# A change to a kernel

A Trainium2 kernel in Tile for eight cores. Each change is traced through the code before it is run; then its result is given, and at the end why.

## The inputs

From the reference program:

~~~python
kernel_name = 'mk_macaron_d1_jaxref_r8_4e8ae1'
~~~

The reference program's inputs, by name, type and shape, before any split over the cores:

~~~text
L0_attn_x: bfloat16 [4, 512, 128]
L0_attn_in_proj_w: bfloat16 [512, 128]
L0_attn_conv_w: bfloat16 [256, 1, 4]
L0_attn_conv_b: bfloat16 [256]
L0_attn_x_proj_w: bfloat16 [40, 256]
L0_attn_dt_proj_w: bfloat16 [256, 8]
L0_attn_dt_proj_b: bfloat16 [256]
L0_attn_A_log: bfloat16 [256, 16]
L0_attn_D: bfloat16 [256]
L0_attn_out_proj_w: bfloat16 [128, 256]
L0_ffn_gate_w: bfloat16 [8, 128]
L0_ffn_w1: bfloat16 [8, 512, 128]
L0_ffn_w2: bfloat16 [8, 128, 512]
L0_ffn_w3: bfloat16 [8, 512, 128]
~~~

## The kernel

This version passes the check below.

~~~python
from itertools import zip_longest
from concourse import mybir
import concourse.bass as bass
F32 = mybir.dt.float32
BF = mybir.dt.bfloat16
I32 = mybir.dt.int32
U32 = mybir.dt.uint32
AF = mybir.ActivationFunctionType
OP = mybir.AluOpType
AX = mybir.AxisListType
ET = mybir.EngineType
ALL8 = [list(range(8))]
def input_shard_spec():
    quarter = ("core_b", "hbm")
    return {
        "L0_attn_x": ("core_a", quarter, None),
        "L0_attn_A_log": (quarter, None),
        "L0_attn_dt_proj_w": (quarter, None),
        "L0_attn_dt_proj_b": (quarter,),
        "L0_attn_D": (quarter,),
    }
def weave(*gens):
    for _ in zip_longest(*gens):
        pass
def run(gen):
    for _ in gen:
        pass
def kernel(tc, ins, outs):
    nc = tc.nc
    ins = {k: v[(slice(None),) * len(v.shape)] for k, v in ins.items()}
    with tc.sbuf_pool(name="w", bufs=1) as wp, tc.sbuf_pool(name="a", bufs=1) as ap, \
            tc.sbuf_pool(name="d", bufs=3) as dp, tc.psum_pool(name="ps", bufs=1) as ps:
        with tc.manual_schedule(engines={ET.PE, ET.Activation, ET.DVE, ET.SP}):
            body(tc, nc, ins, outs, wp, ap, dp, ps)
def body(tc, nc, ins, outs, wp, ap, dp, ps):
    V, S, G, T = nc.vector, nc.scalar, nc.gpsimd, nc.tensor
    def pbank(tag="h", bufs=4, dt=F32, shape=(128, 512)):
        return ps.tile(list(shape), dt, name="ps_" + tag, tag=tag, bufs=bufs)
    def mbank(dt=F32, shape=(128, 512)):
        return pbank(tag="m", bufs=1, dt=dt, shape=shape)
    def ybank(shape=(128, 512)):
        return pbank(tag="y", bufs=1, shape=shape)
    def abank(shape=(128, 512)):
        return pbank(tag="acc", bufs=2, shape=shape)
    pool_ops = []
    def abank_bf(shape):
        return pbank(tag="acc", bufs=2, dt=BF, shape=shape)
    x_bf = ap.tile([128, 2, 128], BF, name="x_bf")
    gw = wp.tile([8, 128], BF, name="gw")
    w1T = wp.tile([128, 1, 4096], BF, name="w1T")
    w3T = wp.tile([128, 1, 4096], BF, name="w3T")
    w2T = wp.tile([128, 4, 1024], BF, name="w2T")
    w1f = ins["L0_ffn_w1"].rearrange("e f h -> (e f) h")
    w3f = ins["L0_ffn_w3"].rearrange("e f h -> (e f) h")
    w2f = ins["L0_ffn_w2"].rearrange("e h f -> (e h) f")
    alog = wp.tile([64, 16], BF, name="alog")
    ipn = wp.tile([128, 4, 128], BF, name="ipn")
    opn = wp.tile([128, 256], BF, name="opn")
    xpn = wp.tile([40, 256], BF, name="xpn")
    dtw = wp.tile([64, 8], BF, name="dtw")
    cw = wp.tile([128, 2, 4], BF, name="cw")
    vec = wp.tile([128, 2], BF, name="vec")
    vq = wp.tile([64, 2], BF, name="vq")
    def ld1(dst, src, a, b):
        nc.sync.dma_start_transpose(out=dst[:, :, a * 512:b * 512], in_=src[a * 512:b * 512])
    def ld2(a, b):
        nc.sync.dma_start_transpose(out=w2T[:, :, a * 128:b * 128], in_=w2f[a * 128:b * 128])
    nc.sync.dma_start(out=x_bf[:], in_=ins["L0_attn_x"].rearrange("b p c -> p b c"))
    nc.scalar.dma_start(out=gw[:], in_=ins["L0_ffn_gate_w"])
    S.preload_act_table_set("natural_log_exp_and_others")
    def loads():
        for d_, s_ in ((alog[:], ins["L0_attn_A_log"]), (ipn[:], ins["L0_attn_in_proj_w"].rearrange("(c p) h -> p c h", p=128)),
                       (cw[:], ins["L0_attn_conv_w"].rearrange("(c p) o k -> p c (o k)", p=128)),
                       (dtw[:], ins["L0_attn_dt_proj_w"]),
                       (xpn[:], ins["L0_attn_x_proj_w"]),
                       (opn[:], ins["L0_attn_out_proj_w"]),
                       (vec[:], ins["L0_attn_conv_b"].rearrange("(c p) -> p c", p=128)),
                       (vq[:, 0:1], ins["L0_attn_dt_proj_b"].rearrange("(p o) -> p o", o=1)),
                       (vq[:, 1:2], ins["L0_attn_D"].rearrange("(p o) -> p o", o=1))):
            nc.gpsimd.dma_start(out=d_, in_=s_)
        for a, b in ((0, 2), (2, 5), (5, 8)):
            ld1(w1T, w1f, a, b)
            ld1(w3T, w3f, a, b)
            ld2(a, b)
    hot = wp.tile([128, 512], BF, name="hot")
    V.memset(hot[:], 0.0)
    eps_t = wp.tile([128, 1], F32, name="eps_t")
    V.memset(eps_t[:], 1e-5)
    ones = wp.tile([128, 1], BF, name="ones")
    V.memset(ones[:], 1.0)
    onesf = wp.tile([128, 1], F32, name="onesf")
    V.memset(onesf[:], 1.0)
    pid_v = V.partition_id()
    g4 = V.snap((pid_v // 4) * 4)
    half = V.snap((pid_v // 2) % 2)
    oth = V.snap(1 - half)
    vhs = (half, oth)
    sub = V.snap((pid_v % 2) * 64)
    sbo = V.snap(64 - sub)
    subs = (sub, sbo)
    blocks = [[V.snap(hv * 128 + sv) for sv in subs] for hv in vhs]
    def x_own(j):
        return x_bf[:, j, :]
    idb = wp.tile([128, 128], BF, name="idb")
    idf = wp.tile([128, 128], F32, name="idf")
    G.affine_select(out=idf[:], in_=onesf[:].broadcast_to([128, 128]), compare_op=OP.is_equal, fill=0.0, base=0,
                    pattern=[[-1, 128]], channel_multiplier=1)
    V.tensor_copy(idb[:], idf[:])
    iota8 = wp.tile([128, 8], F32, name="iota8")
    G.iota(iota8[:], pattern=[[1, 8]], base=0, channel_multiplier=0, allow_small_or_imprecise_dtypes=True)
    def warm(src, n):
        wpst = ybank()
        for _ in range(n):
            T.matmul(wpst[:, 0:src.free_size()], hot[:, 0:128], src, start=True, stop=True)
    loads()
    def g_stats(xt, js, mv):
        st = dp.tile([128, 2, 6], F32, name="st", tag="st")
        for j in js:
            V.bn_stats(st[:, j, :], xt(j))
        yield
        for j in js:
            V.bn_aggr(mv[:, j, :], st[:, j, :])
        yield
    def g_rstd_dve(mv, r, js):
        jl = slice(js[0], js[-1] + 1)
        n = len(js)
        v = dp.tile([128, n, 1], F32, name="v", tag="v")
        V.tensor_scalar(v[:], mv[:, jl, 1:2], 1e-5, None, OP.add)
        yield
        yb = dp.tile([128, n, 1], I32, name="yb", tag="yb")
        V.tensor_scalar(yb[:], v[:].bitcast(I32), 1, None, OP.logical_shift_right)
        yield
        yi = dp.tile([128, n, 1], I32, name="yi", tag="yi")
        V.tensor_scalar(yi[:], yb[:], -1.0, 1597463007.0, OP.mult, OP.add)
        yield
        y = yi[:].bitcast(F32)
        for it in range(2):
            t1 = dp.tile([128, n, 1], F32, name="t1", tag="t1")
            V.scalar_tensor_tensor(t1[:], y, -0.5, y, OP.mult, OP.mult)
            yield
            t2 = dp.tile([128, n, 1], F32, name="t2", tag="t2")
            V.tensor_tensor(t2[:], t1[:], v[:], OP.mult)
            yield
            yn = r[:, jl, :] if it == 1 else dp.tile([128, n, 1], F32, name="yn", tag="yn")[:]
            V.scalar_tensor_tensor(yn, t2[:], 1.5, y, OP.add, OP.mult)
            y = yn
            yield
    def rstd_act(mv, r, js):
        jl = slice(js[0], js[-1] + 1)
        lv = dp.tile([128, len(js), 1], F32, name="lv", tag="lv")
        S.activation(lv[:], mv[:, jl, 1:2], AF.Ln, bias=eps_t[:])
        S.activation(r[:, jl, :], lv[:], AF.Exp, scale=-0.5)
    def apply_ln(out, xt, mv, r, j):
        V.tensor_scalar(out[:, j, :], xt(j), mv[:, j, 0:1], r[:, j, :], OP.subtract, OP.mult)
    class F:
        pass
    def ffn_state():
        f = F()
        f.mv = ap.tile([128, 2, 2], F32, name="mv", tag="mv", bufs=2)
        f.r = ap.tile([128, 2, 1], F32, name="r", tag="r", bufs=2)
        f.xn = ap.tile([128, 2, 128], F32, name="xn", tag="xn", bufs=2)
        f.xnT = ap.tile([128, 2, 128], BF, name="xnT", tag="xnT", bufs=2)
        f.xnTf = ap.tile([128, 2, 128], F32, name="xnTf", tag="xnTf", bufs=2)
        f.wt = ap.tile([128, 2, 8], BF, name="wt", tag="wt", bufs=2)
        return f
    def transp(f, js, gap):
        pt = mbank(shape=(128, 2, 128))
        for j in js:
            T.transpose(pt[:, j, :], f.xn[:, j, :], idf[:])
        for j in js:
            V.tensor_copy(f.xnT[:, j, :], pt[:, j, :])
        jl = slice(js[0], js[-1] + 1)
        V.tensor_copy(f.xnTf[:, jl, :], pt[:, jl, :])
        warm(hot[:, 0:128], gap)
    def g_gate(f, js):
        n = len(js)
        jl = slice(js[0], js[-1] + 1)
        sp = mbank(shape=(128, n, 8))
        for k, j in enumerate(js):
            T.matmul(sp[:, k, :], f.xnTf[:, j, :], gT[:], start=True, stop=True)
        def tl(name, shape, dt=F32):
            return dp.tile([128] + list(shape), dt, name=name, tag="g_" + name, bufs=2)
        s = sp
        yield
        top = tl("top", (n, 8))
        idx = tl("idx", (n, 8), U32)
        for k in range(n):
            V.max(top[:, k, :], s[:, k, :])
        yield
        for k in range(n):
            V.max_index(idx[:, k, :], top[:, k, :], s[:, k, :])
        SH = [128, n, 2, 8]
        tk = top[:, :, 0:2].unsqueeze(3).broadcast_to(SH)
        d = tl("d", (n, 2, 8))
        V.tensor_tensor(d[:], tk, top[:].unsqueeze(2).broadcast_to(SH), OP.subtract)
        yield
        ab = tl("ab", (n, 8))
        V.scalar_tensor_tensor(ab[:], top[:], -1.0, top[:], OP.mult, OP.max)
        th = tl("th", (n, 2, 8))
        S.activation(th[:], d[:], AF.Tanh, scale=0.5)
        yield
        idxf = tl("idxf", (n, 2))
        V.tensor_copy(idxf[:], idx[:, :, 0:2])
        fac = tl("fac", (n, 2, 8))
        V.tensor_tensor(fac[:], tk, ab[:].unsqueeze(2).broadcast_to(SH), OP.max)
        yield
        oh = tl("oh", (n, 2, 8))
        V.tensor_tensor(oh[:], iota8[:].unsqueeze(1).unsqueeze(1).broadcast_to(SH),
                        idxf[:].unsqueeze(3).broadcast_to(SH), OP.is_equal)
        keep = tl("keep", (n, 2, 8))
        V.scalar_tensor_tensor(keep[:], fac[:], 0.02, d[:], OP.mult, OP.is_ge)
        yield
        den = tl("den", (n, 2, 8))
        V.tensor_scalar(den[:], th[:], 1.0, -0.5, OP.add, OP.mult)
        V.memset(keep[:, :, 1, 0:1], 0.0)
        yield
        V.reciprocal(den[:], den[:])
        num = tl("num", (n, 2, 8))
        V.scalar_tensor_tensor(num[:], th[:], 1.0, keep[:], OP.subtract, OP.mult)
        yield
        ee = tl("ee", (n, 2, 8))
        V.tensor_tensor(ee[:], num[:], den[:], OP.mult)
        yield
        ssum = tl("ssum", (n, 2))
        V.tensor_reduce(ssum[:], ee[:], AX.X, OP.add)
        yield
        V.reciprocal(ssum[:], ssum[:])
        yield
        wk = tl("wk", (n, 2, 8))
        V.tensor_tensor(wk[:], oh[:], ssum[:].unsqueeze(3).broadcast_to(SH), OP.mult)
        yield
        V.tensor_tensor(f.wt[:, jl, :], wk[:, :, 0, :], wk[:, :, 1, :], OP.add)
        yield
    def unit_h1(f, e, j):
        h1 = pbank()
        for c in range(4):
            T.matmul(h1[:, c * 128:(c + 1) * 128], w1T[:, 0, e * 512 + c * 128:e * 512 + (c + 1) * 128],
                     f.xnT[:, j, :], start=True, stop=True)
        s1 = ap.tile([128, 512], BF, name="s1", tag="s1", bufs=16)
        S.activation(s1[:], h1[:], AF.Silu)
        return s1
    def unit_h3(e, rhs, s1, mode):
        h3 = pbank()
        for c in range(4):
            T.matmul(h3[:, c * 128:(c + 1) * 128], w3T[:, 0, e * 512 + c * 128:e * 512 + (c + 1) * 128],
                     rhs, start=True, stop=True)
        hh = ap.tile([128, 512], BF, name="hh", tag="hh", bufs=8)
        if mode != "D":
            t3 = dp.tile([128, 512], BF, name="t3", tag="t3", bufs=4)
            S.copy(t3[:], h3[:])
            if mode == "P":
                pool_ops.append(G.tensor_tensor(hh[:], t3[:], s1[:], OP.mult))
            else:
                V.tensor_tensor(hh[:], t3[:], s1[:], OP.mult)
        else:
            V.tensor_tensor(hh[:], h3[:], s1[:], OP.mult)
        return hh
    def unit_y(e, hh, y, start, stop):
        for c in range(4):
            T.matmul(y, hh[:, c * 128:(c + 1) * 128], w2T[:, c, e * 128:(e + 1) * 128],
                     start=start and c == 0, stop=stop and c == 3)
    idb4 = idb[:].unsqueeze(1).broadcast_to([128, 4, 128])
    vecf = wp.tile([128, 2], F32, name="vecf")
    vqf = wp.tile([64, 2], F32, name="vqf")
    cwo = wp.tile([128, 2, 4], BF, name="cwo")
    wcn = wp.tile([128, 2, 4, 128], BF, name="wcn")
    ipz = wp.tile([128, 1, 128], BF, name="ipz")
    idbr = wp.tile([128, 128], BF, name="idbr")
    xpp = wp.tile([40, 2, 2, 64], BF, name="xpp")
    wc = wp.tile([128, 2, 4, 128], BF, name="wc")
    wz = wp.tile([128, 64], BF, name="wz")
    opT = wp.tile([64, 4, 128], BF, name="opT")
    xpT = wp.tile([128, 2, 32], BF, name="xpT")
    wB = wp.tile([128, 2, 8, 16], BF, name="wB")
    wC = wp.tile([128, 2, 8, 16], BF, name="wC")
    dtwT = wp.tile([8, 64], BF, name="dtwT")
    wdt = wp.tile([128, 2, 64], BF, name="wdt")
    dD = wp.tile([64, 64], BF, name="dD")
    def g_prep():
        for a in range(2):
            V.tensor_copy(idbr[:, 64 * a:64 * a + 64], idb[:, bass.ds(subs[a], 64)])
        for c in range(2):
            V.tensor_copy(cwo[:, c:c + 1, :], cw[:, bass.ds(vhs[c], 1), :])
        yield
        for c in range(2):
            V.tensor_tensor(wcn[:, c], ipn[:, bass.ds(vhs[c], 1), :].broadcast_to([128, 4, 128]),
                            cwo[:, c, :].unsqueeze(2).broadcast_to([128, 4, 128]), OP.mult)
            warm(hot[:], 2)
            tp = pbank(shape=(128, 4, 128))
            for k in range(4):
                T.matmul(tp[:, k], wcn[:, c, k, :], idbr[:], start=True, stop=True)
            S.copy(wc[:, c], tp[:])
            yield
        V.tensor_copy(ipz[:], ipn[:, bass.ds(half + 2, 1), :])
        for c in range(2):
            for a in range(2):
                V.tensor_copy(xpp[:, c, a, :], xpn[:, bass.ds(blocks[c][a], 64)])
        warm(hot[:], 4)
        tz = pbank(shape=(128, 66))
        T.matmul(tz[:, 0:64], ipz[:, 0, :], idbr[:, 0:64], start=True, stop=True)
        T.matmul(tz[:, 64:66], idbr[:], vec[:], start=True, stop=True)
        tp = pbank(dt=BF, shape=(128, 512))
        T.transpose(tp[:8, 0:64], dtw[:], idb[:64, :64])
        for c in range(2):
            T.transpose(tp[:, 64 + c * 40:104 + c * 40], xpp[:, c].rearrange("p a f -> p (a f)"), idb[:40, :40])
        V.tensor_copy(wz[:], tz[:, 0:64])
        for c in range(2):
            V.tensor_copy(vecf[:, c:c + 1], tz[:, bass.ds(vhs[c] + 64, 1)])
        warm(hot[:], 4)
        V.tensor_copy(dtwT[:], tp[:8, 0:64])
        V.tensor_copy(xpT[:], tp[:, 64:144].rearrange("p (c f) -> p c f", c=2)[:, :, 8:40])
        yield
        wps2 = pbank(shape=(128, 2, 64))
        for c in range(2):
            T.matmul(wps2[:, c, :], xpp[0:8, c].rearrange("p a f -> p (a f)"), dtwT[:], start=True, stop=True)
        V.tensor_copy(wdt[:], wps2[:])
        V.tensor_copy(wB[:], xpT[:, :, 0:16].unsqueeze(2).broadcast_to([128, 2, 8, 16]))
        V.tensor_copy(wC[:], xpT[:, :, 16:32].unsqueeze(2).broadcast_to([128, 2, 8, 16]))
        V.tensor_copy(vqf[:], vq[:])
        yield
        tq = pbank(dt=BF, shape=(64, 4, 128))
        for r in range(4):
            T.transpose(tq[:, r], opn[:, r * 64:(r + 1) * 64], idb[:])
        V.tensor_copy(opT[:], tq[:])
        V.tensor_scalar(dD[:], idb[:64, :64], vqf[:, 1:2], None, OP.mult)
        warm(hot[:], 5)
        yield
    f = ffn_state()
    An = wp.tile([64, 16], F32, name="An")
    gT = wp.tile([128, 8], F32, name="gT")
    gps = mbank(dt=BF, shape=(128, 8))
    Ab = wp.tile([64, 16], BF, name="Ab")
    warm(hot[:], 5)
    T.transpose(gps[:], gw[:], idb[:8, :8])
    warm(hot[:], 3)
    for j in range(2):
        run(g_stats(x_own, (j,), f.mv))
        if j:
            V.tensor_copy(gT[:], gps[:])
        rstd_act(f.mv, f.r, (j,))
    S.activation(An[:], alog[:], AF.Exp)
    S.preload_act_table_set("silu_and_others")
    for j in range(2):
        apply_ln(f.xn, x_own, f.mv, f.r, j)
    transp(f, (0, 1), 2)
    V.tensor_scalar(Ab[:], An[:], -1.0, None, OP.mult)
    R = wp.tile([64, 8, 8, 16], BF, name="R")
    RA = wp.tile([64, 8, 8, 16], BF, name="RA")
    E0 = wp.tile([128, 120], BF, name="E0")
    ygs = [ap.tile([64, 8, 128], BF, name="ygs%d" % j) for j in range(2)]
    def select(dst, src):
        G.affine_select(out=dst[:].rearrange("p i a s -> p (i a) s"), in_=src, compare_op=OP.is_equal, fill=0.0,
                        base=0, pattern=[[-1, 64], [0, 16]], channel_multiplier=1)
    def consts_a():
        select(R, ones[:64].unsqueeze(1).broadcast_to([64, 64, 16]))
    def consts_b():
        select(RA, Ab[:].unsqueeze(1).broadcast_to([64, 64, 16]))
    def consts_c():
        G.affine_select(out=E0[:], in_=ones[:].broadcast_to([128, 120]), compare_op=OP.is_ge, fill=0.0, base=16 * 56,
                        pattern=[[-16, 120]], channel_multiplier=1)
        G.affine_select(out=E0[:], in_=E0[:], compare_op=OP.is_ge, fill=0.0, base=15 - 16 * 56,
                        pattern=[[16, 120]], channel_multiplier=-1)
        for j in range(2):
            G.memset(ygs[j][:], 0.0)
    consts_a()
    def g_ffn(f, js, resid, out, order, modes, side_steps, batched, early=0, mid=None, on_done=None, lag=3):
        xs = ap.tile([128, 2, 8, 128], BF, name="xs", tag="xs")
        ready = set()
        st = {"gate": False, "n": 0}
        def g_scale_x(j, q):
            wps = pbank(shape=(128, 4, 128))
            for k in range(4):
                T.matmul(wps[:, k, :], f.wt[:, j, 4 * q + k:4 * q + k + 1].broadcast_to([128, 128]), idb[:],
                         start=True, stop=True)
            V.tensor_tensor(xs[:, j, 4 * q:4 * q + 4, :], wps[:], f.xnT[:, j:j + 1, :].broadcast_to([128, 4, 128]), OP.mult)
            ready.add((j, q))
            yield
        def g_chain():
            yield from g_gate(f, js)
            st["gate"] = True
            yield
            for j in js:
                for q in range(2):
                    if (j, q) not in batched:
                        yield from g_scale_x(j, q)
            if mid is not None:
                while st["n"] < 10:
                    yield
                yield from mid
        chain = g_chain()
        sides = [chain]
        s1, tick, todo = {}, 0, []
        ybanks, ycount = {}, {}
        accs, left = {}, {j: sum(4 if (j, q) in batched else 16 for q in range(2)) for j in js}
        full = dict(left)
        outq = []
        def step_side(n):
            for _ in range(n):
                if sides and next(sides[0], "end") == "end":
                    sides.pop(0)
        def acc_mm(j, a, b):
            if j not in accs:
                accs[j] = abank((128, 128))
            T.matmul(accs[j][:], a, b, start=left[j] == full[j], stop=left[j] == 1)
            left[j] -= 1
            if left[j] == 0:
                V.tensor_tensor(out[:, j, :], accs[j][:], resid(j), OP.add)
                outq.append(j)
                if on_done is not None:
                    sides.append(on_done(j, st))
        def do_y(e, j, hh):
            key = (j, e // 4)
            if key not in batched:
                for c in range(4):
                    acc_mm(j, hh[:, c * 128:(c + 1) * 128], w2T[:, c, e * 128:(e + 1) * 128])
                return
            if key not in ybanks:
                ybanks[key] = ybank((128, 4, 128)) if len(ybanks) % 2 == 0 else mbank(shape=(128, 4, 128))
            unit_y(e, hh, ybanks[key][:, e % 4], True, True)
            ycount[key] = ycount.get(key, 0) + 1
            if ycount[key] == 4:
                todo.append((tick + 1, lambda: do_scale(key)))
        def do_scale(key):
            j, q = key
            while not st["gate"]:
                next(chain)
            sc = ap.tile([128, 4, 128], BF, name="sc", tag="sc", bufs=3)
            V.tensor_tensor(sc[:], ybanks[key][:], f.wt[:, j, 4 * q:4 * q + 4].unsqueeze(2).broadcast_to([128, 4, 128]), OP.mult)
            todo.append((tick + 2, lambda: do_acc(j, sc)))
        def do_acc(j, sc):
            for k in range(4):
                acc_mm(j, idb[:], sc[:, k, :])
        def service():
            for it in sorted([i for i in todo if i[0] <= tick], key=lambda i: i[0]):
                todo.remove(it)
                it[1]()
        for kind, unit in order:
            if kind == "h":
                s1[unit] = unit_h1(f, *unit)
                if st["n"] == 0:
                    step_side(early)
                    yield None
                continue
            tick += 1
            if kind == "g":
                e, j = unit
                mode = modes[st["n"]]
                st["n"] += 1
                rhs = f.xnT[:, j, :]
                if (j, e // 4) not in batched:
                    while (j, e // 4) not in ready:
                        next(chain)
                    rhs = xs[:, j, e, :]
                hh = unit_h3(e, rhs, s1[e, j], mode)
                todo.append((tick + (lag + 2 if mode == "P" else lag), lambda e=e, j=j, hh=hh: do_y(e, j, hh)))
            service()
            step_side(side_steps)
            yield None
            while outq:
                yield outq.pop(0)
        while todo:
            tick += 1
            service()
            for g_ in list(sides):
                if next(g_, "end") == "end":
                    sides.remove(g_)
            while outq:
                yield outq.pop(0)
        st["n"] = 99
        while sides:
            for g_ in list(sides):
                if next(g_, "end") == "end":
                    sides.remove(g_)
    x1 = ap.tile([128, 2, 128], F32, name="x1")
    def ahead(units, look):
        o = [("h", u_) for u_ in units[:look]]
        for n, u_ in enumerate(units):
            if n + look < len(units):
                o.append(("h", units[n + look]))
            o.append(("g", u_))
        return o
    U = [(0, 0), (1, 0), (0, 1), (1, 1), (2, 0), (3, 0), (4, 0), (2, 1), (3, 1), (5, 0), (6, 0), (7, 0),
         (4, 1), (5, 1), (6, 1), (7, 1)]
    order1 = ahead(U[:4], 4)
    for a, b in ((4, 9), (9, 16)):
        order1 += [("h", U[a]), ("h", U[a + 1]), ("w", 0), ("h", U[a + 2]), ("w", 0), ("h", U[a + 3])]
        order1 += ahead(U[a:b], 4)[4:]
    xn2 = ap.tile([128, 2, 128], BF, name="xn2")
    mine = ap.tile([128, 2, 128], BF, name="mine")
    every = ap.tile([128, 2, 8, 128], BF, name="every")
    mv2 = ap.tile([128, 2, 2], F32, name="mv2")
    r2 = ap.tile([128, 2, 1], F32, name="r2")
    def exchange(dst, src, after=None):
        with tc.collective(replica_groups=ALL8, shared_outs=[dst], sems=1) as cc:
            n_ = cc.remote_dma_broadcast_einops(dst, src, remote_sem=cc.sems[0], repeat="R p f -> S p R f")
            cc.wait_inc(cc.sems[0], n_, acquire=[dst])
            if after is not None:
                after()
    def g_ln2(j, st):
        while st["n"] < 16:
            yield
        if j == 0:
            S.preload_act_table_set("natural_log_exp_and_others")
        yield from g_stats(lambda q: x1[:, q, :], (j,), mv2)
        rstd_act(mv2, r2, (j,))
        if j == 1:
            S.preload_act_table_set("silu_and_others")
        yield
        yield
        apply_ln(xn2, lambda q: x1[:, q, :], mv2, r2, j)
        warm(hot[:], 3)
        yield
        pt2 = pbank(dt=BF, shape=(128, 128))
        T.transpose(pt2[:], xn2[:, j, :], idb[:])
        V.tensor_copy(mine[:, j], pt2[:])
        yield
        exchange(every[:, j], mine[:, j, :])
        if j == 1:
            consts_b()
            consts_c()
        yield
    u = [ap.tile([128, 2, 512], BF, name="u%d" % j) for j in range(2)]
    sz = [ap.tile([64, 512], BF, name="sz%d" % j) for j in range(2)]
    dt_ = [ap.tile([64, 512], BF, name="dt%d" % j) for j in range(2)]
    dtu = [ap.tile([64, 512], BF, name="dtu%d" % j) for j in range(2)]
    Br = [ap.tile([128, 512], BF, name="Br%d" % j) for j in range(2)]
    Cr = [ap.tile([128, 512], BF, name="Cr%d" % j) for j in range(2)]
    x2 = ap.tile([128, 2, 128], F32, name="x2")
    x3 = ap.tile([128, 2, 128], BF, name="x3")
    yall = [ap.tile([64, 8, 128], BF, name="yall%d" % j) for j in range(2)]
    yo = [ap.tile([64, 4, 128], BF, name="yo%d" % j) for j in range(2)]
    yps = {}
    def conv(J, c):
        up = pbank()
        xj = every[:, J].rearrange("p r t -> p (r t)")
        for k in (3, 2, 1, 0):
            T.matmul(up[:, 3 - k:512], wc[:, c, k, :], xj[:, bass.ds(col0, 509 + k)], start=(k == 3), stop=(k == 0))
        S.activation(u[J][:, c, :], up[:], AF.Silu, bias=vecf[:, c:c + 1])
    def gate_z(J):
        zp = pbank(shape=(64, 512))
        T.matmul(zp[:], wz[:], every[:, J].rearrange("p r t -> p (r t)")[:, bass.ds(col0, 512)], start=True, stop=True)
        S.activation(sz[J][:], zp[:], AF.Silu)
    banks = {}
    def pre_proj(J):
        bk = (pbank(shape=(64, 512)), pbank(), (ybank, mbank)[J](shape=(128, 512)))
        banks[J] = bk
        for q, w_ in enumerate((wdt, wB, wC)):
            for c in range(2):
                wq = w_[:, c] if q == 0 else w_[:, c].rearrange("p a b -> p (a b)")
                T.matmul(bk[q][:], wq, u[J][:, c, :], start=(c == 0), stop=(c == 1))
        S.activation(dt_[J][:], bk[0][:], AF.Softplus, bias=vqf[:, 0:1])
    def pre_rest(J):
        V.tensor_copy(Br[J][:], banks[J][1][:])
        if J == 0:
            V.tensor_tensor(dtu[J][:], dt_[J][:], u[J][0:64, 0, :], OP.mult)
        V.tensor_copy(Cr[J][:], banks[J][2][:])
        if J == 1:
            V.tensor_tensor(dtu[J][:], dt_[J][:], u[J][0:64, 0, :], OP.mult)
    def yp_start(J):
        yps[J] = abank((64, 512))
        T.matmul(yps[J][:], dD[:], u[J][0:64, 0, :], start=True, stop=False)
    dBs, hss, dAs, pend, nmm = {}, {}, {}, [], {0: 0, 1: 0}
    ON_POOL = (1, 4, 9, 12, 14)
    def front(k):
        J, i = k // 8, k % 8
        p1, p2 = pbank(), pbank()
        for p_, w_, x_ in ((p1, RA, dt_), (p2, R, dtu)):
            T.matmul(p_[:], w_[:, i].rearrange("p a b -> p (a b)"), x_[J][:], start=True, stop=True)
        dAs[k] = dp.tile([128, 512], F32, name="dA", tag="dA", bufs=8)
        dBs[k] = dp.tile([128, 512], BF, name="dB", tag="dB", bufs=8)
        S.activation(dAs[k][:], p1[:], AF.Exp)
        if k < 2:
            V.tensor_tensor(dBs[k][:], p2[:], Br[J][:], OP.mult)
        else:
            dx = dp.tile([128, 512], BF, name="dx", tag="dx", bufs=6)
            S.copy(dx[:], p2[:])
            G.tensor_tensor(dBs[k][:], dx[:], Br[J][:], OP.mult)
    def hc(k, slot):
        hC = dp.tile([128, 512], BF, name="hC", tag="hC", bufs=6)
        eng, lag = (G, 3) if k in ON_POOL else (V, 1)
        eng.tensor_tensor(hC[:], hss[k][:], Cr[k // 8][:], OP.mult)
        pend.append((slot + lag, k, hC))
    def e0(it):
        pend.remove(it)
        J, i = it[1] // 8, it[1] % 8
        if J not in yps:
            yp_start(J)
        nmm[J] += 1
        T.matmul(yps[J][:], E0[:, 56 - 8 * i:120 - 8 * i], it[2][:], start=False, stop=(nmm[J] == 8))
    def g_back(k, slot):
        hss[k] = dp.tile([128, 512], BF, name="hs", tag="hs", bufs=6)
        V.tensor_tensor_scan(hss[k][:], dAs[k][:], dBs[k][:], 0.0, OP.mult, OP.add)
        yield
        if k % 8:
            hc(k - 1, slot)
            yield
        if k % 8 == 7:
            hc(k, slot)
            for it in [q for q in pend if q[1] // 8 == k // 8]:
                e0(it)
        for it in [q for q in pend if q[0] <= slot]:
            e0(it)
    def finish_half(J):
        assert nmm[J] == 8
        V.tensor_tensor(ygs[J][:, bass.ds(g4, 4), :], yps[J][:].rearrange("p (h t) -> p h t", h=4),
                        sz[J][:].rearrange("p (h t) -> p h t", h=4), OP.mult)
        with tc.collective(replica_groups=ALL8, shared_outs=[yall[J][:]], sems=1) as cc:
            n_ = cc.remote_dma_broadcast_einops(yall[J][:], ygs[J][:], remote_sem=cc.sems[0], rearrange="R p S f -> S p R f")
            cc.wait_inc(cc.sems[0], n_, acquire=[yall[J][:]])
    f2 = ffn_state()
    fin = ap.tile([128, 2, 8, 128], BF, name="fin")
    def store(j):
        for g in range(2):
            nc.sync.dma_start(out=outs[0][2 * g + j].rearrange("(q p) c -> p q c", p=128), in_=fin[:, j, 4 * g:4 * g + 4, :])
    def g_second(j):
        V.tensor_copy(yo[j][:], yall[j][:, bass.ds(g4, 4), :])
        op_ = pbank(shape=(128, 128))
        for r in range(4):
            T.matmul(op_[:], yo[j][:, r], opT[:, r, :], start=(r == 0), stop=(r == 3))
        yield
        V.tensor_tensor(x2[:, j, :], op_[:], x1[:, j, :], OP.add)
        xv = lambda q: x2[:, q, :]
        yield from g_stats(xv, (j,), f2.mv)
        if j == 0:
            rstd_act(f2.mv, f2.r, (j,))
            S.preload_act_table_set("silu_and_others")
        else:
            yield from g_rstd_dve(f2.mv, f2.r, (j,))
        yield
        apply_ln(f2.xn, xv, f2.mv, f2.r, j)
        yield
        transp(f2, (j,), 1)
        yield
        for q in g_ffn(f2, (j,), xv, x3, ahead([(e, j) for e in range(8)], 3), ("APAPAADD", "DPDAPDAD")[j], 2, ((j, 0),), 2):
            if q is not None:
                exchange(fin[:, j], x3[:, j, :], lambda: store(j))
            yield
    with tc.manual_schedule(engines={ET.Pool}):
        for q in g_ffn(f, (0, 1), x_own, x1, order1, "DADADPDPDPDPDADD", 2, ((0, 0), (1, 0)), 1, None, g_ln2):
            pass
        run(g_prep())
        pid_t = T.partition_id()
        col0 = T.snap((pid_t // 4) * 512)
        conv(0, 0)
        gate_z(0)
        conv(0, 1)
        gate_z(1)
        conv(1, 0)
        conv(1, 1)
        for J in range(2):
            pre_proj(J)
        S.preload_act_table_set("natural_log_exp_and_others")
        pre_rest(0)
        yp_start(0)
        nf, second = 0, iter(())
        for slot in range(17):
            while nf < 16 and nf <= slot + 3:
                front(nf)
                nf += 1
                if nf == 2:
                    pre_rest(1)
            if slot < 9:
                warm(hot[:], 1)
            if slot >= 1:
                for _ in g_back(slot - 1, slot):
                    if slot >= 11:
                        next(second, None)
            if slot == 8:
                finish_half(0)
                second = g_second(0)
        finish_half(1)
        for _ in range(14):
            next(second, None)
        third = g_second(1)
        weave(second, third)
~~~

## The check

Each version is built for the chip and then run in the instruction-level simulator with its race detector on. The run must end, and the outputs must be finite and agree with the reference within bounds. A version can fail by a data race, a semaphore race, a deadlock, NaN or inf, wrong values, a read of memory that it has not written, or a refusal by the build. The simulator fills memory that was never written with NaN and refuses most reads of bytes that still belong to an earlier tile. Tile gives a tile its slot at its first write; tiles of one tag take their slots in the order in which the code first writes them, while other ready work may be reordered; a deadlock over slots is found when the kernel is built.

## Change 1, to the kernel above

~~~diff
--- before.py
+++ after.py
@@ -276,26 +276,30 @@
     dtwT = wp.tile([8, 64], BF, name="dtwT")
     wdt = wp.tile([128, 2, 64], BF, name="wdt")
     dD = wp.tile([64, 64], BF, name="dD")
+    def prep_pool():
+        pid_g = G.partition_id()
+        hv = G.snap((pid_g // 2) % 2)
+        hvs = (hv, G.snap(1 - hv))
+        sg = G.snap((pid_g % 2) * 64)
+        sgs = (sg, G.snap(64 - sg))
+        for c in range(2):
+            G.tensor_copy(cwo[:, c:c + 1, :], cw[:, bass.ds(hvs[c], 1), :])
+        for a in range(2):
+            G.tensor_copy(idbr[:, 64 * a:64 * a + 64], idb[:, bass.ds(sgs[a], 64)])
+        for c in range(2):
+            G.tensor_tensor(wcn[:, c], ipn[:, bass.ds(hvs[c], 1), :].broadcast_to([128, 4, 128]),
+                            cwo[:, c, :].unsqueeze(2).broadcast_to([128, 4, 128]), OP.mult)
+        G.tensor_copy(ipz[:], ipn[:, bass.ds(G.snap(hv + 2), 1), :])
+        for c in range(2):
+            for a in range(2):
+                G.tensor_copy(xpp[:, c, a, :], xpn[:, bass.ds(G.snap(hvs[c] * 128 + sgs[a]), 64)])
     def g_prep():
-        for a in range(2):
-            V.tensor_copy(idbr[:, 64 * a:64 * a + 64], idb[:, bass.ds(subs[a], 64)])
         for c in range(2):
-            V.tensor_copy(cwo[:, c:c + 1, :], cw[:, bass.ds(vhs[c], 1), :])
-        yield
-        for c in range(2):
-            V.tensor_tensor(wcn[:, c], ipn[:, bass.ds(vhs[c], 1), :].broadcast_to([128, 4, 128]),
-                            cwo[:, c, :].unsqueeze(2).broadcast_to([128, 4, 128]), OP.mult)
-            warm(hot[:], 2)
             tp = pbank(shape=(128, 4, 128))
             for k in range(4):
                 T.matmul(tp[:, k], wcn[:, c, k, :], idbr[:], start=True, stop=True)
             S.copy(wc[:, c], tp[:])
             yield
-        V.tensor_copy(ipz[:], ipn[:, bass.ds(half + 2, 1), :])
-        for c in range(2):
-            for a in range(2):
-                V.tensor_copy(xpp[:, c, a, :], xpn[:, bass.ds(blocks[c][a], 64)])
-        warm(hot[:], 4)
         tz = pbank(shape=(128, 66))
         T.matmul(tz[:, 0:64], ipz[:, 0, :], idbr[:, 0:64], start=True, stop=True)
         T.matmul(tz[:, 64:66], idbr[:], vec[:], start=True, stop=True)
@@ -306,7 +310,6 @@
         V.tensor_copy(wz[:], tz[:, 0:64])
         for c in range(2):
             V.tensor_copy(vecf[:, c:c + 1], tz[:, bass.ds(vhs[c] + 64, 1)])
-        warm(hot[:], 4)
         V.tensor_copy(dtwT[:], tp[:8, 0:64])
         V.tensor_copy(xpT[:], tp[:, 64:144].rearrange("p (c f) -> p c f", c=2)[:, :, 8:40])
         yield
@@ -323,7 +326,6 @@
             T.transpose(tq[:, r], opn[:, r * 64:(r + 1) * 64], idb[:])
         V.tensor_copy(opT[:], tq[:])
         V.tensor_scalar(dD[:], idb[:64, :64], vqf[:, 1:2], None, OP.mult)
-        warm(hot[:], 5)
         yield
     f = ffn_state()
     An = wp.tile([64, 16], F32, name="An")
@@ -362,6 +364,7 @@
                         pattern=[[16, 120]], channel_multiplier=-1)
         for j in range(2):
             G.memset(ygs[j][:], 0.0)
+    prep_pool()
     consts_a()
     def g_ffn(f, js, resid, out, order, modes, side_steps, batched, early=0, mid=None, on_done=None, lag=3):
         xs = ap.tile([128, 2, 8, 128], BF, name="xs", tag="xs")
@@ -384,7 +387,7 @@
                     if (j, q) not in batched:
                         yield from g_scale_x(j, q)
             if mid is not None:
-                while st["n"] < 10:
+                while st["n"] < 4:
                     yield
                 yield from mid
         chain = g_chain()
@@ -514,8 +517,12 @@
         T.transpose(pt2[:], xn2[:, j, :], idb[:])
         V.tensor_copy(mine[:, j], pt2[:])
         yield
-        exchange(every[:, j], mine[:, j, :])
         if j == 1:
+            with tc.collective(replica_groups=ALL8, shared_outs=[every[:]], sems=2) as cc:
+                ns = [cc.remote_dma_broadcast_einops(every[:, q], mine[:, q, :], remote_sem=cc.sems[q],
+                                                     repeat="R p f -> S p R f") for q in range(2)]
+                for q in range(2):
+                    cc.wait_inc(cc.sems[q], ns[q], acquire=[every[:, q]])
             consts_b()
             consts_c()
         yield
@@ -636,9 +643,9 @@
                 exchange(fin[:, j], x3[:, j, :], lambda: store(j))
             yield
     with tc.manual_schedule(engines={ET.Pool}):
-        for q in g_ffn(f, (0, 1), x_own, x1, order1, "DADADPDPDPDPDADD", 2, ((0, 0), (1, 0)), 1, None, g_ln2):
+        for q in g_ffn(f, (0, 1), x_own, x1, order1, "DADADPDPDPDPDADD", 2, ((0, 0), (1, 0)), 1, g_prep(), g_ln2):
             pass
-        run(g_prep())
+        warm(hot[:], 4)
         pid_t = T.partition_id()
         col0 = T.snap((pid_t // 4) * 512)
         conv(0, 0)
~~~

### Trace

1. The hunks, in order.
 - `prep_pool` is new. On Pool it computes `hv`, `sg` and offsets, then writes `cwo`, `idbr`, `wcn`, `ipz` and `xpp` from `cw`, `idb`, `ipn` and `xpn`.
 - `g_prep` loses those writes, one yield and its four `warm` calls. Its `h` banks `tp`, `tz`, `tp`, `wps2` and `tq` stay.
 - `prep_pool()` is called before `consts_a()`.
 - The threshold in `g_chain` goes from 10 to 4.
 - In `g_ln2`, two `exchange` calls become one collective at `j == 1`, with two semaphores and the whole of `every` as `shared_outs`.
 - The first `g_ffn` gets `g_prep()` as `mid`. `run(g_prep())` becomes `warm(hot[:], 4)`.

2. Operands of `prep_pool`. Does any Pool instruction touch PSUM, which the Trainium skill forbids? `cw`, `ipn` and `xpn` are `wp` tiles filled by DMA, and `idb` is a `wp` tile written by `V.tensor_copy(idb[:], idf[:])`. All five outputs are `wp` tiles too. Shapes: `cwo[:, c:c+1, :]` is [128,1,4] against `cw[:, ds, :]` [128,1,4]; `wcn[:, c]` is [128,4,128], as are both broadcast inputs; `xpp[:, c, a, :]` is [40,64]. Every operand is SBUF bf16.

3. Offset values. For core 5: `hv` = (5//2)%2 = 0, `hvs` = (0,1), `sg` = 64, `sgs` = (64,0). `ipz` takes block 2. `xpn` offsets are 64, 0, 192, 128, each with length 64 inside 256. For core 7: `hv` = 1, `hv+2` = 3 of 4 blocks, and the largest `xpn` offset is 128+64 = 192, ending at 256. These equal the Vector formulas `half`, `oth`, `sub`, `sbo`, computed in Pool's own registers rather than borrowed from Vector. In bounds and the same values.

4. Same-engine dependency on Pool. `wcn` reads `cwo`, which Pool has just written. The Trainium skill warns that consecutive Pool instructions are no barrier between Q7 cores when a core reads another core's partitions. Here each partition reads only its own row, all operands starting at partition 0, so each core reads its own 16 partitions. The dependency is also on a tracked tile, `cwo`, so it is recorded in any case.

5. Names and readers. `g_prep` reads `wcn`, `idbr`, `ipz` and `xpp`. `prep_pool()` is called before the first `g_ffn` is iterated, so the writers are recorded before `T.matmul(tp[:, k], wcn[:, c, k, :], idbr[:], ...)`. `g_prep()` in the call only makes the generator. `vecf` still uses `vhs` and `tz`, both kept. `blocks` is only left unused. Nothing is read before it has a writer.

6. Does `g_prep` run to its end? `g_chain` holds `yield from mid`, and `g_ffn` ends with `while sides:`, which steps every generator until "end". So `wc`, `wz`, `wdt`, `wB`, `wC`, `opT` and `dD` are all recorded before `conv(0, 0)`. The threshold `st["n"] < 4` cannot hold it for ever, since `n` reaches 16.

7. When does it run? The gate chain is stepped twice per tick. Unit (4,0), at n = 6, forces `while (j, e // 4) not in ready: next(chain)` through the (0,1) scaling if it has not happened. (1,1) follows, then `mid` with its five yields. The forced loop stops when `ready` holds the key, and all `ready.add` calls come before `mid`; the chain is therefore not exhausted while something still needs it.

8. PSUM slots while the FFN is live. Could `g_prep` take a slot that an open accumulation holds? Tags `y` and `m` have one buffer each; `ybanks[(0,0)]` takes `y` and `ybanks[(1,0)]` takes `m`, and both can be open around this time. A `warm` there would write a new `y` tile in the middle of the batch, while PE must still write the older one: a cycle. All four `warm` lines of `g_prep` (2, 4, 4, 5) are removed. The remaining tiles use tag `h`.

9. Tag `h`, four slots. At most `tz` and `tp` are open together in `g_prep`, and both are read by `V.tensor_copy(wz...)`, `vecf`, `dtwT` and `xpT` before the next yield. `h1`, `h3` and `wps` are likewise consumed in the call that writes them. Every writer waits only for readers earlier in PE, ACT and DVE program order, so no cycle forms. `start=True` of `g_prep` clears bits only in its own bank; `accs[j]` sits in `acc`, two other banks. This closes.

10. Pool order. `prep_pool` is traced where Pool is not under a manual schedule, so its instructions may move among ready work. It needs only loads, `idb` and iota-era constants, none of which waits on the FFN. PE's wait for `wcn` therefore ends. A mode P multiply (first at n = 5) needs `t3` from ACT, which needs PE; in traced order `prep_pool` precedes it, so no cycle is shown. ACT work in `g_prep` is only `S.copy`, which the Trainium skill lists as filler in every set.

11. Merged collective: is `mine[:, 0]` written first? This depends on row block 0 finishing first. In `U`, (7,0) is unit 11, mode P, lag 3+2 = 5; (7,1) is unit 15, mode D, lag 3. With unit 11 at tick t, unit 15 is at t+4. Row 0's last `do_y` falls at t+5, row 1's at t+7. The batched parts are done earlier: (3,0) is unit 5 and (3,1) unit 8, and their scale and accumulate add about lag+1+2 = 6 to 8 ticks. For unit 8 in mode P: 5+1+2 = 8 after tick t-3, thus t+5, still before t+7.

12. Continuing: could row 0 be later than t+5? Unit 5, mode P, is before unit 8 by three units or more, so its batch is accumulated by about t+2. Row 0 is appended to `sides` at t+5 and row 1 at t+7, both after n = 16. The two generators have equal yields, and each trailing-loop pass steps all of `sides` in list order. Row 0 stays two steps ahead, so `V.tensor_copy(mine[:, j], pt2[:])` for j = 0 is traced before row 1's collective.

13. Semaphores of that collective. Each broadcast has its own: `remote_sem=cc.sems[q]`, with `cc.wait_inc(cc.sems[q], ns[q], acquire=[every[:, q]])`. Increments for half 0 cannot fill the wait for half 1, the hazard the Trainium skill describes for two DMAs sharing a semaphore. Both sends are issued before the first wait, and neither needs the other's arrival. `shared_outs=[every[:]]` covers both destinations, and both halves are acquired before the `conv` reads. The number of descriptors outstanding is not visible, so nothing rests on it.

14. The collective's neighbours. `consts_b()` and `consts_c()` still follow on Pool, and their outputs `RA`, `E0` and `ygs` are first used after `conv`. The closing `warm(hot[:], 4)` takes `y` after the FFN's batch was read by `do_scale`, and `pre_proj(0)` takes it later. `early=1`, `mid=g_prep()` and `on_done=g_ln2` land in the right parameters.

15. Weighing. No fault was followed to a failure. The riskiest new access is the read of `mine[:, 0]` from row 1's generator, closed by the tick order of step 12. Next is `g_prep` inside the FFN, closed by the removal of its `warm` lines. What remains is builder behaviour for Pool registers outside a manual schedule and for two sends in one collective. The forecast is a pass.

Verdict before the run: it passes the check (chance of passing: 82 in 100).

### Result

The version passed the check.

## Why change 1 passed

A near version deadlocked:

~~~text
concourse.bass_interp.DeadlockException: Deadlock detected!
Tile ps_y_498 (needed by I-499, InstMatmult from kernel.py::114) is waiting for a slot of tag 'y' of pool 'ps' (bufs=1); all of that tag's slots are held by ps_y_368.
If the tiles on a line above must be live at the same time, raise bufs= for their tag or give some of them another tag.
Core 0, ins I-500, InstMatmult from kernel.py::114 deadlocked waiting for instruction I-499, InstMatmult from kernel.py::114 to start in instruction I-500
Core 0, ins I-501, InstMatmult from kernel.py::114 deadlocked waiting for instruction I-500, InstMatmult from kernel.py::114 to start in instruction I-501
[cut]
~~~

From that version to this one:

~~~diff
--- before.py
+++ after.py
@@ -327,5 +327,4 @@
         V.tensor_copy(opT[:], tq[:])
         V.tensor_scalar(dD[:], idb[:64, :64], vqf[:, 1:2], None, OP.mult)
-        warm(hot[:], 5)
         yield
     f = ffn_state()
~~~

The easiest place to break was tag `y`, which has one buffer. `ybanks[(0, 0)]` takes it for four units, and `g_prep` now runs inside the first `g_ffn`. By hand count, with `early` 1 and two side steps per tick, the last piece of `g_prep` is traced at tick 9. Units (0,0) and (1,0) are written into the bank at ticks 4 and 5, (2,0) at 10 and (3,0) at 13; `do_scale` reads it at 14.

The near version kept `warm(hot[:], 5)` in that last piece, and `warm` opens with `ybank()`. The message reports `ps_y_498` waiting for the slot that `ps_y_368` holds: likely the warm tile and the (0,0) bank. PE is under `manual_schedule`, so the bank's remaining matmuls stand behind the warm matmul that waits for them. The deciding rule, one slot and fixed PE order, comes from the code and the message.

With that line gone, `g_prep` uses only tag `h`, and its banks are read in the same piece. In the earlier kernel, `mid` was `None` and `run(g_prep())` came after the loop, so the same warm found `y` already read. The `warm(hot[:], 3)` in `g_ln2` is safe: row 0 starts at tick 21.

On a chip. No chip run of this version is shown, and a pass in the simulator leaves that open.

The trace in hindsight. Step 8 decided it: it named the cycle that the near version then met, and the removal that avoids it.

Step 11 is false at "For unit 8 in mode P: 5+1+2 = 8 after tick t-3, thus t+5". Index 8 of the modes is D, and unit 8 runs at tick 11, which is t-5 with t = 16. The batch's last write is unit 7's (mode P, tick 10), so it is accumulated at tick 18, t+2. Step 12's "by about t+2" for row 0's batch is tick 16, t. Row 0 at t+5 and row 1 at t+7 stand.

The pass settles, for the checker only, the builder doubts of step 15: Pool registers outside the manual schedule and two sends in one collective.

To carry over. When a generator is moved inside a loop that holds a one-buffer PSUM bank open over several units, check every helper in it, warm-up matmuls included, for that tag. Count the ticks at which the bank is open, because PE order is fixed under the manual schedule.
